# A change to a kernel

A Trainium2 kernel in raw Bass for eight cores. Each change is traced through the code before it is run; then its result is given, and at the end why.

## The kernel

This version passes the check below. Parts that the changes do not touch are left out, as marked.

~~~python
import collections
import numpy as np
import ml_dtypes
import concourse.bass as bass
import concourse.mybir as mybir
from concourse.bass_utils import run_bass_kernel_spmd
F32 = mybir.dt.float32
BF16 = mybir.dt.bfloat16
U32 = mybir.dt.uint32
U16 = mybir.dt.uint16
AF = mybir.ActivationFunctionType
ALU = mybir.AluOpType
# ... lines 13 to 32 left out
SEMS = {
# ... lines 34 to 39 left out
    "zmm": 0, "zev": 0, "tail": 0, "halo": 0, "conv": 0, "xv": 0, "gate": 0, "pmm": 0, "pp": 0,
    "turn": 0, "frac": 0, "abs": 0, "cos": 0, "val": 0, "scan": 0, "carry": 0, "sq": 0,
    "msq": 0, "pe": 0, "ln_m": 0, "rn": 0, "gr": 0, "y": 0,
    "outmm": 0, "mul1": 0, "add1": 0, "sums": 0, "var1": 0, "rstd1": 0, "norm1": 0,
# ... lines 44 to 46 left out
    "d_cs": 0, "d_wp": 2, "d_wv": 0, "proj": 0, "pev": 0, "rotmm": 0, "rt": 0, "rope": 0, "psq": 0,
    "selmm": 0, "nrm": 0, "vones": 0, "vmm": 0, "vev_v": 0, "vev_a": 0, "bnd_v": 0, "bnd_a": 0,
    "bnd_t": 0,
    "d_wm": 0, "d_af": 2, "wset": 0, "wsc": 0, "wex": 0, "wmul": 0, "wpv": 0, "wn": 0,
    "wcp": 0,
    "d_xo": 2, "d_out": 2, "d_wdT": 0, "fset": 0, "un": 0, "ev": 0, "s2": 0, "nm": 0, "red": 0,
# ... lines 53 to 56 left out
class Ctx:
# ... lines 58 to 61 left out
    def din(self, name, shape, dt=F32):
        self.H[name] = self.nc.dram_tensor(name, list(shape), dt, kind="ExternalInput").ap()
    def dout(self, name, shape, dt=F32):
        self.H[name] = self.nc.dram_tensor(name, list(shape), dt, kind="ExternalOutput").ap()
    def dtmp(self, name, shape, dt=F32):
        self.H[name] = self.nc.dram_tensor(name, list(shape), dt, kind="Internal").ap()
    def sbuf(self, name, shape, dt):
        cm = self.nc.sbuf_tensor(name, list(shape), dt)
        h = cm.__enter__()
        self.held.append(cm)
        return h
    def psum(self, name, shape):
        cm = self.nc.psum_tensor(name, list(shape), F32)
        h = cm.__enter__()
        self.held.append(cm)
# ... lines 77 to 79 left out
    def free_to(self, mark):
        while len(self.held) > mark:
            self.held.pop().__exit__(None, None, None)
    def semaphores(self):
        cms, fields = [], []
        def one(name):
            cms.append(self.nc.semaphore(name))
            return cms[-1].__enter__()
        for name, n in SEMS.items():
            fields.append([one(f"{name}{i}") for i in range(n)] if n else one(name))
        self.S = Sems(*fields)
# ... lines 91 to 173 left out
def host_l1_consts():
# ... lines 175 to 186 left out
    for hh in range(2):
        for d in range(16):
            cosf[hh * 64 + d] = np.cos(ang[d % 8])
# ... lines 190 to 264 left out
def front_sync(sy, K):
    S, H = K.S, K.H
    wv = H["L0_ffn_weight"].rearrange("(k n p) d -> k p n d", p=128, n=2)
    xv = H["x0"].rearrange("(k n p) d -> k p n d", p=128, n=2)
    def load_pair(n):
        sy.dma_start(out=K.xt[n % 3][:].rearrange("p (n d) -> p n d", n=2),
                     in_=wv[n] if n < 4 else xv[n - 4]).then_inc(S.d_xt[n % 3], 16)
# ... lines 272 to 313 left out
    it, kind = n // 2, n % 2
# ... lines 315 to 317 left out
def front_gpsimd(gp, K):
    S, H = K.S, K.H
# ... lines 320 to 331 left out
    S = K.S
    ve.tensor_scalar(out=dst, in0=src, scalar1=10.0, scalar2=None, op0=ALU.min).then_inc(S.ht_v)
    ve.wait_ge(S.ht_a, 2 * i + 1)
    ve.tensor_scalar(out=tmp, in0=dst, scalar1=1.0, scalar2=None, op0=ALU.add).then_inc(S.ht_v)
# ... lines 336 to 338 left out
    ve.scalar_tensor_tensor(out=tmp, in0=dst, scalar=-1.0, in1=tmp, op0=ALU.add,
                            op1=ALU.mult).then_inc(S.ht_v)
def half_tanh_scalar(sc, K, i, dst, tmp):
    S = K.S
    sc.wait_ge(S.ht_v, 4 * i + 1)
    sc.activation(dst, dst, AF.Exp, bias=0.0, scale=8.0).then_inc(S.ht_a)
    sc.wait_ge(S.ht_v, 4 * i + 4)
    sc.activation(dst, tmp, AF.Exp, bias=0.0, scale=0.5 * LN2).then_inc(S.ht_a)
def quant(ve, K, m, src, out, f_s, wide, early=None, late=None):
    S, c, qs = K.S, K.vc, K.qs
# ... lines 349 to 353 left out
    ve.tensor_reduce(amax, s3, AX.X, ALU.max, apply_absolute_value=True).then_inc(*c.next())
# ... lines 355 to 361 left out
        ve.tensor_scalar(out=scl, in0=scl, scalar1=0.25, scalar2=1e-30,
                         op0=ALU.mult, op1=ALU.max).then_inc(*c.next())
    else:
        ve.tensor_scalar(out=K.pwq[:], in0=amax, scalar1=0.25, scalar2=None,
                         op0=ALU.mult).then_inc(*c.next())
        ve.tensor_scalar(out=scl, in0=amax, scalar1=f_s, scalar2=1e-30,
                         op0=ALU.mult, op1=ALU.max).then_inc(*c.next())
# ... lines 369 to 380 left out
    ve.tensor_scalar(out=qc[:], in0=qc[:], scalar1=1.0, scalar2=96.0,
                     op0=ALU.max, op1=ALU.mult).then_inc(*c.next())
# ... lines 383 to 389 left out
    ve.tensor_scalar(out=q1[:], in0=q1[:], scalar1=6.0, scalar2=-6.0,
                     op0=ALU.min, op1=ALU.max).then_inc(*c.next())
# ... lines 392 to 396 left out
    S, c, fac, fb, fbh, lst = K.S, K.vc, K.fac, K.fb, K.fbh, K.lst
# ... lines 398 to 400 left out
        ve.tensor_scalar(out=L[:, 4:6], in0=L[:, 0:2], scalar1=-1.0 / D, scalar2=None,
                         op0=ALU.mult).then_inc(S.mom_v)
# ... lines 403 to 405 left out
        ve.scalar_tensor_tensor(out=L[:, 6:8], in0=L[:, 2:4], scalar=1.0 / D, in1=L[:, 6:8],
                                op0=ALU.mult, op1=ALU.subtract).then_inc(S.mom_v)
# ... lines 408 to 431 left out
    ve.tensor_scalar(out=fac[:, 3:4], in0=fac[:, 1:2], scalar1=0.25, scalar2=None, op0=ALU.mult)
# ... lines 433 to 436 left out
        ve.tensor_scalar(out=fb[r:r + 1, :], in0=fb[r:r + 1, :], scalar1=fac[r:r + 1, 2:3],
                         scalar2=None, op0=ALU.mult).then_inc(*c.next())
# ... lines 439 to 455 left out
    S, c, dv3, svec, qa = K.S, K.vc, K.dv3, K.svec, K.qa
# ... lines 457 to 462 left out
    ve.tensor_scalar(out=dv3[:, 0:3], in0=dv3[:, 0:3], scalar1=dv3[:, 3:4], scalar2=None,
                     op0=ALU.mult).then_inc(S.tw_v)
# ... lines 465 to 467 left out
    ve.tensor_scalar(out=K.dv128[:, 3:4], in0=K.dv128[:, 2:3], scalar1=-1.0, scalar2=None,
                     op0=ALU.mult)
    ve.tensor_scalar(out=K.thd[:], in0=K.thd[:], scalar1=float(1.0 / (2 * np.pi)),
                     scalar2=None, op0=ALU.mult)
    for j in range(8):
        ve.tensor_scalar(out=K.wyb[:, j * 128:(j + 1) * 128],
                         in0=K.wy_f[:, j * 128:(j + 1) * 128], scalar1=K.nsr[:, j:j + 1],
                         scalar2=None, op0=ALU.mult)
# ... lines 476 to 479 left out
    ve.tensor_scalar(out=sr_c, in0=sr_z[:, 0:T], scalar1=svec[:, 0:1], scalar2=None,
                     op0=ALU.mult).then_inc(*c.next())
    for tap in range(1, 4):
        ve.wait_ge(*c.last())
        ve.scalar_tensor_tensor(out=sr_c, in0=sr_z[:, tap:T + tap], scalar=svec[:, tap:tap + 1],
                                in1=sr_c, op0=ALU.mult, op1=ALU.add).then_inc(*c.next())
    ve.wait_ge(*c.last())
    ve.tensor_scalar(out=sr_c, in0=sr_c, scalar1=svec[:, 4:5], scalar2=svec[:, 6:7],
                     op0=ALU.add, op1=ALU.mult).then_inc(*c.next())
    ve.wait_ge(*c.last())
    ve.tensor_scalar(out=sr_c, in0=sr_c, scalar1=20.0, scalar2=-20.0, op0=ALU.min,
                     op1=ALU.max).then_inc(*c.next())
# ... lines 492 to 494 left out
    ve.scalar_tensor_tensor(out=sr_c, in0=K.negt, scalar=svec[:, 7:8], in1=sr_c, op0=ALU.mult,
                            op1=ALU.add).then_inc(S.tw_v)
# ... lines 497 to 500 left out
    ve.tensor_scalar(out=sr_d, in0=sr_d, scalar1=1e-4, scalar2=None,
                     op0=ALU.max).then_inc(*c.next())
    ve.wait_ge(*c.last())
    ve.scalar_tensor_tensor(out=sr_d, in0=sr_d, scalar=256.0 * 1e-5, in1=sr_d, op0=ALU.mult,
                            op1=ALU.mult).then_inc(*c.next())
# ... lines 506 to 510 left out
    S, lst, PS = K.S, K.lst, K.PS
# ... lines 512 to 574 left out
    sc.activation(K.sr_c, K.sr_c, AF.Exp, bias=0.0, scale=1.0).then_inc(S.tw_a)
def front_tensor(te, K):
    S, PS, xn_fm = K.S, K.PS, K.xn_fm
# ... lines 578 to 616 left out
NI = 16
def alloc_rec(K):
    K.zr = [K.sbuf(f"zr{i}", (128, W + 4), BF16) for i in TWO]
    K.ztail = K.sbuf("ztail", (128, 16 * 4), BF16)
    K.xv = [K.sbuf(f"xv{i}", (128, W), F32) for i in TWO]
    K.gate = [K.sbuf(f"gate{i}", (128, W), BF16) for i in TWO]
    K.pp = [K.sbuf(f"pp{i}", (128, W), BF16) for i in TWO]
    K.ut = K.sbuf("ut", (128, W), F32)
    K.frac = [K.sbuf(f"frac{i}", (128, W), F32) for i in TWO]
# ... lines 626 to 629 left out
    K.sq = [[K.sbuf(f"sq{r}{i}", (128, W), BF16) for i in TWO] for r in TWO]
    K.carr = K.sbuf("carr", (128, 64), F32)
    K.lst1 = K.sbuf("lst1", (128, 16 * 8), F32)
    K.rn = K.sbuf("rn", (128, W), BF16)
    K.gr = K.sbuf("gr", (128, W), BF16)
# ... lines 635 to 637 left out
    K.sums_x = [(K.sbuf("sgt", (128, D), F32), K.sbuf("xres", (128, D), F32)),
                (K.xv[0], K.xv[1]), (K.frac[0], K.frac[1])]
# ... lines 640 to 649 left out
def next_kind(s):
    it, m = divmod(s, 4)
    return m - 1 if m in (1, 2) and it + 1 < NI else None
def rec_pairs():
    order = [("z", 0), ("c", 0), ("z", 1), ("c", 1), ("p", 0)]
    for s in range(NS):
        it, m = divmod(s, 4)
        if next_kind(s) is not None:
            n = 2 * (it + 1) + next_kind(s)
            order += [("z", n), ("c", n)]
        if m == 2 and it + 1 < NI:
            order.append(("p", it + 1))
        j, q = divmod(s - 35, 4)
        if q == 0 and 0 <= j < 7:
            order.append(("o", j))
# ... lines 665 to 667 left out
def rec_gpsimd(gp, K):
    S, z = K.S, K.zr
    def halo(n):
        h, c, kind = n // 16, n // 2 % 8, n % 2
        fc = c + 8 * kind
        if n >= 2:
            gp.wait_ge(S.conv, n - 1)
        if h == 0:
            gp.memset(z[kind][:, 0:3], 0.0).then_inc(S.halo)
            gp.wait_ge(S.zev, n + 1)
            gp.tensor_copy(K.ztail[:, fc * 4:fc * 4 + 3], z[kind][:, W:W + 3]).then_inc(S.tail)
        else:
            if n == 16:
                gp.wait_ge(S.tail, 16)
            gp.tensor_copy(z[kind][:, 0:3], K.ztail[:, fc * 4:fc * 4 + 3]).then_inc(S.halo)
    def next_weight(n):
        if n + 3 < 2 * NI:
            gp.wait_ge(S.conv, n + 1)
# ... lines 686 to 690 left out
    for s in range(NS):
        it, m = divmod(s, 4)
        if next_kind(s) is not None:
            halo(2 * (it + 1) + next_kind(s))
        if s < 32:
            for r in TWO:
                ci = 2 * s + r
                gp.wait_ge(S.scan, ci + 1)
                gp.tensor_copy(K.carr[:, ci:ci + 1],
                               K.cs[r][s % 2][:, W - 1:W]).then_inc(S.carry)
        if next_kind(s) is not None:
# ... lines 702 to 705 left out
def rec_sync(sy, K):
    S = K.S
    xr = K.H["x0"].rearrange("(n p) d -> n p d", p=128)
    x1v = K.H["x1"].rearrange("(n p) d -> n p d", p=128)
    def load_x(i):
        k, last = out_place(i)
        if k:
            sy.wait_ge(S.frac, 64)
            sy.wait_ge(S.turn, 64)
            sy.wait_ge(S.abs, 64)
        if last is not None:
# ... lines 717 to 722 left out
    def turn(i):
# ... lines 724 to 729 left out
    for s in range(NS):
# ... lines 731 to 735 left out
        if q == 2 and 0 <= j < 8:
            turn(j)
# ... lines 738 to 742 left out
    for i in range(8, 18):
# ... lines 744 to 747 left out
        if i > 8:
            turn(i - 2)
# ... lines 750 to 752 left out
def rec_tensor(te, K):
    S, PS, xn_fm, wz, zr, kexp = K.S, K.PS, K.xn_fm, K.wz, K.zr, K.kexp
    order = rec_pairs()
    at = {key: i for i, key in enumerate(order)}
    freed = {"z": lambda n: (S.zev, n + 1),
             "c": lambda n: (S.gate if n % 2 else S.xv, n // 2 + 1),
             "p": lambda it: (S.pp, it + 1), "o": lambda j: (S.mul1, j + 1)}
# ... lines 760 to 775 left out
    def project_conv(n):
# ... lines 777 to 785 left out
        mm.then_inc(S.conv)
# ... lines 787 to 794 left out
    def contract(s):
        it, m = divmod(s, 4)
# ... lines 797 to 804 left out
        te.wait_ge(S.sq, s + 1)
        for r in TWO:
            for s2 in TWO:
                mm = te.matmul(K.PM[:, s2 * 512:(s2 + 1) * 512], K.bones[:],
                               K.sq[r][k][:, s2 * 512:(s2 + 1) * 512],
# ... lines 810 to 822 left out
        il = i % 8
        te.wait_ge(S.y, 8 * (i // 8) + 8)
        for s in TWO:
            for c in range(8):
                mm = te.matmul(P[:, s * 512:(s + 1) * 512],
                               y_of(K, i // 8, c)[:, il * 128:(il + 1) * 128],
                               K.wout[:, c * D + s * 512:c * D + s * 512 + 512],
                               start=(c == 0), stop=(c == 7))
        mm.then_inc(S.outmm)
    for n in TWO:
        project_z(n)
        project_conv(n)
    poly(0)
    for s in range(NS):
        it, m = divmod(s, 4)
        kind = next_kind(s)
        if kind is not None:
            project_z(2 * (it + 1) + kind)
        if s > 0:
            contract(s - 1)
        if kind is not None:
            project_conv(2 * (it + 1) + kind)
        if m == 2 and it + 1 < NI:
            poly(it + 1)
        j, q = divmod(s - 35, 4)
        if q == 0 and 0 <= j < 7:
            P = pair("o", j)
            if j == 0:
                te.wait_ge(S.d_wout, 16)
            project_out(j, P)
    contract(NS - 1)
    project_out(7, pair("o", 7))
    last = at["o", 7]
    for i in range(8, 16):
        if i >= 12:
            te.wait_ge(S.mul1, i - 3)
        elif i >= 10:
            te.wait_ge(*((S.y, 16) if i == 10 else (S.ln_m, 16)))
        else:
            was, k = order[last] if last % 2 == i % 4 else order[last - 1]
            te.wait_ge(*freed[was](k))
        project_out(i, PS[:, (i % 4) * 1024:(i % 4 + 1) * 1024])
def rec_scalar(sc, K):
    S, xv, frac, sqd = K.S, K.xv, K.frac, K.sqd
    at = {key: i for i, key in enumerate(rec_pairs())}
# ... lines 868 to 876 stand in the diff
    def conv_out(n):
        it, kind = n // 2, n % 2
        b, fc = it % 2, it % 8 + 8 * kind
# ... lines 880 to 906 stand in the diff
            sc.wait_ge(*sqd_free.pop())
        sc.activation(sqd[:], frac[k][:], AF.Abs, bias=0.0, scale=1.0).then_inc(S.abs)
# ... lines 909 to 915 stand in the diff
            sc.wait_ge(S.pe, s - 1)
        sc.wait_ge(S.scan, 2 * s + 2)
        sc.activation(K.sq[0][k][:], K.cs[0][k][:], AF.Square, bias=0.0, scale=1.0)
# ... lines 919 to 927 stand in the diff
        sc.activation(K.rn[:], sqd[:], AF.Exp, bias=0.0, scale=-0.5).then_inc(S.rn)
# ... lines 929 to 935 stand in the diff
        sc.wait_ge(*K.ac.last())
        sc.activation(sqd[:], g[:], AF.Square, bias=0.0, scale=1.0,
                      accum_out=L[:, 1:2]).then_inc(S.sums)
        sqd_free.append((S.sums, i + 1))
    def inv_std(i):
        L = K.lst1[:, i * 8:(i + 1) * 8]
        sc.wait_ge(S.var1, i + 1)
        sc.activation(L[:, 4:5], L[:, 3:4], AF.Ln, bias=K.epst[:, 0:1],
                      scale=1.0).then_inc(*K.ac.next())
        sc.wait_ge(*K.ac.last())
        sc.activation(L[:, 5:6], L[:, 4:5], AF.Exp, bias=0.0, scale=-0.5).then_inc(S.rstd1)
    for n in TWO:
        z_in(n)
        conv_out(n)
    turn(0)
    sincos(0)
    turn(1)
    for s in range(NS):
        it, m = divmod(s, 4)
        kind = next_kind(s)
        if s > 0:
            squares(s - 1)
        if m == 1 and it > 0:
            scale_of(it - 1)
            if 0 <= it - 9 < 8:
                inv_std(it - 9)
        if kind is not None:
            z_in(2 * (it + 1) + kind)
        if s + 1 < NS:
            sincos(s + 1)
        if s + 2 < NS:
            turn(s + 2)
        if kind is not None:
            conv_out(2 * (it + 1) + kind)
        j, q = divmod(s - 35, 4)
        if q == 1 and 0 <= j < 8:
            sums(j)
    squares(NS - 1)
    scale_of(NI - 1)
    sums(7)
    for i in range(8, 18):
        if i < 16:
            sums(i)
        if i < 17:
            inv_std(i - 1)
def rec_vector(ve, K):
    S, c_, PS, dv, ut, frac, xv = K.S, K.vc, K.PS, K.dv128, K.ut, K.frac, K.xv
    at = {key: i for i, key in enumerate(rec_pairs())}
    def poly(it):
        b = it % 2
        ve.wait_ge(S.xv, it + 1)
        ve.tensor_scalar(out=ut[:], in0=xv[b][:], scalar1=dv[:, 3:4], scalar2=dv[:, 1:2],
                         op0=ALU.mult, op1=ALU.add).then_inc(*c_.next())
        ve.wait_ge(*c_.last())
        ve.tensor_tensor(ut[:], xv[b][:], ut[:], ALU.mult).then_inc(*c_.next())
        ve.wait_ge(S.pmm, it + 1)
        ve.wait_ge(*c_.last())
        ve.scalar_tensor_tensor(out=K.pp[b][:], in0=ut[:], scalar=dv[:, 0:1],
                                in1=pair_of(K, at["p", it]), op0=ALU.add,
                                op1=ALU.mult).then_inc(S.pp)
    def whole(s):
        ve.wait_ge(S.turn, s + 1)
        ve.tensor_scalar(out=frac[s % 2][:], in0=frac[s % 2][:], scalar1=MAGIC, scalar2=None,
                         op0=ALU.subtract).then_inc(*c_.next())
    def rest(s, n):
        it, m = divmod(s, 4)
        c, b = it % 8, it % 2
        ve.wait_ge(S.v_chain, n)
        ve.scalar_tensor_tensor(out=frac[s % 2][:], in0=xv[b][:],
                                scalar=K.thd[:, c * 4 + m:c * 4 + m + 1], in1=frac[s % 2][:],
                                op0=ALU.mult, op1=ALU.subtract).then_inc(S.frac)
# ... lines 1007 to 1013 stand in the diff
        ve.tensor_tensor(K.vr[r][:], K.pp[it % 2][:], (K.sn if r else K.cn)[s % 2][:],
                         ALU.mult).then_inc(S.val)
# ... lines 1016 to 1048 stand in the diff
        ve.wait_ge(S.d_x[k], 16 * d_x_count(i))
        ve.wait_ge(S.mul1, i + 1)
        ve.tensor_tensor(g[:], g[:], x[:], ALU.add).then_inc(S.add1)
    def moments(i):
        L = K.lst1[:, i * 8:(i + 1) * 8]
        ve.wait_ge(S.sums, i + 1)
        ve.tensor_scalar(out=L[:, 2:3], in0=L[:, 0:1], scalar1=-1.0 / D, scalar2=None,
                         op0=ALU.mult).then_inc(*c_.next())
        ve.wait_ge(*c_.last())
        ve.tensor_tensor(L[:, 3:4], L[:, 2:3], L[:, 2:3], ALU.mult).then_inc(*c_.next())
        ve.wait_ge(*c_.last())
        ve.scalar_tensor_tensor(out=L[:, 3:4], in0=L[:, 1:2], scalar=1.0 / D, in1=L[:, 3:4],
                                op0=ALU.mult, op1=ALU.subtract).then_inc(S.var1)
    def normalize(i):
        g, L = K.sums_x[out_place(i)[0]][0], K.lst1[:, i * 8:(i + 1) * 8]
        ve.wait_ge(S.rstd1, i + 1)
        ve.tensor_scalar(out=K.g0[:, i * D:(i + 1) * D], in0=g[:], scalar1=L[:, 2:3],
                         scalar2=L[:, 5:6], op0=ALU.add, op1=ALU.mult).then_inc(S.norm1)
    poly(0)
    whole(0)
    rest(0, c_.n)
    for s in range(NS):
        it, m = divmod(s, 4)
        nxt = s + 1 < NS
        values(s, 0)
        if nxt:
            whole(s + 1)
        n = c_.n
        values(s, 1)
        if nxt:
            rest(s + 1, n)
        scan(s, 0)
        if m == 1 and it > 0:
            finish_y(it - 1)
        scan(s, 1)
        if m == 2 and it + 1 < NI:
            poly(it + 1)
        j, q = divmod(s - 35, 4)
        if q == 0 and 0 <= j < 7:
            out(j, pair_of(K, at["o", j]))
        if q == 1 and 0 <= j < 8:
            moments(j)
        if q == 2 and 0 <= j < 8:
            normalize(j)
    out(7, pair_of(K, at["o", 7]))
    finish_y(NI - 1)
# ... lines 1095 to 1137 left out
def moe_sync(sy, K):
    S, H = K.S, K.H
# ... lines 1140 to 1158 left out
def moe_gpsimd(gp, K):
    S, H = K.S, K.H
# ... lines 1161 to 1173 left out
    S, PS, X = K.S, K.PS, K.xn_fm
# ... lines 1175 to 1220 left out
    S, PS = K.S, K.PS
# ... lines 1222 to 1234 left out
    S, c, PS, um = K.S, K.vc, K.PS, K.um
# ... lines 1236 to 1286 left out
                for r in (0, 32):
                    ve.tensor_copy(b[r:r + 1, :],
                                   K.bf_f[r:r + 1, k * 1024:(k + 1) * 1024]).then_inc(*c.next())
                ve.wait_ge(*c.last())
                ve.tensor_tensor(b[32:33, :], K.bf_f[32:33, k * 1024:(k + 1) * 1024],
                                 b[32:33, :], ALU.subtract).then_inc(S.bias1)
def alloc_attn(K):
    K.A3 = K.sbuf("A3", (128, 3 * 3072), BF16)
    K.wp = [K.wgu0[:, i * 1024:(i + 1) * 1024] for i in TWO]
    K.raw = [K.wgu0[:, 2048 + i * 1024:3072 + i * 1024] for i in TWO]
def alloc_proj(K):
    K.cosf = K.sbuf("cosf", (128, T), BF16)
    K.sinf = K.sbuf("sinf", (128, T), BF16)
    K.wv = K.RK[:, 0:8192]
    K.rtt = K.sbuf("rtt", (128, 1024), BF16)
def wp_chunk(n):
    return n if n < 16 else 16 + (n - 16) // 2 + 8 * (n % 2 == 0)
def load_wp(gp, K, n):
    gp.dma_start(out=K.wp[n % 2], in_=K.H["l1_wproj"][wp_chunk(n)]).then_inc(K.S.d_wp[n % 2], 16)
def proj_gpsimd(gp, K):
    S = K.S
    gp.wait_ge(S.umm, 32)
    gp.wait_ge(S.inter, 32)
    load_wp(gp, K, 0)
    load_wp(gp, K, 1)
    gp.wait_ge(S.down, 16)
    for s in TWO:
        gp.dma_start(out=K.wv[:, s * 4096:(s + 1) * 4096],
                     in_=K.H["l1_wv"][s]).then_inc(S.d_wv, 16)
    for oc in range(16):
        gp.wait_ge(S.proj, 2 * oc + 2)
        load_wp(gp, K, oc + 2)
def proj_sync(sy, K):
    S, H = K.S, K.H
    sy.wait_ge(S.umm, 32)
    sy.wait_ge(S.inter, 32)
    sy.dma_start(out=K.cosf[:], in_=H["c_cosf"][:, :]).then_inc(S.d_cs, 16)
    sy.dma_start(out=K.sinf[:], in_=H["c_sinf"][:, :]).then_inc(S.d_cs, 16)
def value_evicted(e, K, i):
    e.wait_ge(K.S.vev_a if i % 2 else K.S.vev_v, i // 2 + 1)
def proj_tensor(te, K):
    S, PS, X = K.S, K.PS, K.xn_fm
    def project(n):
        oc, hf, b = n // 2, n % 2, n % 2
        if hf == 0:
# ... lines 1332 to 1339 stand in the diff
                mm = te.matmul(PS[:, b * 1024 + s * 512:b * 1024 + (s + 1) * 512],
                               K.wp[oc % 2][:, dc * 128:(dc + 1) * 128], X[:, o:o + 512],
                               start=(dc == 0), stop=(dc == 7))
        mm.then_inc(S.proj)
    def turn(n):
        te.wait_ge(S.pev, n + 1)
        if n > 0:
            te.wait_ge(S.rt, n)
        for s in TWO:
            mm = te.matmul(PS[:, 2048 + s * 512:2560 + s * 512], K.rot[:],
                           K.raw[n % 2][:, s * 512:(s + 1) * 512], start=True, stop=True)
        mm.then_inc(S.rotmm)
    def norm(n):
        p = n // 2 % 8
        te.wait_ge(S.psq, n + 1)
        if n > 0:
            te.wait_ge(S.nrm, n)
        for s in TWO:
            mm = te.matmul(PS[0:16, 3072 + s * 512:3584 + s * 512],
                           K.sel[:, p * 16:(p + 1) * 16], K.sqr[n % 2][:, s * 512:(s + 1) * 512],
                           start=True, stop=True)
        mm.then_inc(S.selmm)
    def projections(n0):
        for n in range(n0, n0 + 16):
            project(n)
            if n - n0 >= 2:
                norm(n - 2)
            if n - n0 >= 1:
                turn(n - 1)
        norm(n0 + 14)
        turn(n0 + 15)
        norm(n0 + 15)
    te.wait_ge(S.d_l1c, 16 * len(SMALL_L1))
    te.wait_ge(S.l1init, 1)
    te.wait_ge(S.silu1, 16)
    projections(0)
    te.wait_ge(S.d_wv, 32)
    te.wait_ge(S.bias1, 2)
    for i in range(NT):
# ... lines 1379 to 1386 stand in the diff
            for dc in range(8):
                mm = te.matmul(o, X[:, dc * T + i * 128:dc * T + (i + 1) * 128],
                               K.wv[:, s * 4096 + dc * 512:s * 4096 + (dc + 1) * 512],
                               start=False, stop=(dc == 7))
        mm.then_inc(S.vmm)
    projections(16)
    te.wait_ge(S.bnd_v, 2)
    te.matmul(PS[:, 3072:3088], K.ones16[:], K.dg16[:], start=True, stop=True).then_inc(S.bnd_t)
def rope_place(K, n):
    oc, hf = n // 2, n % 2
    dst = K.RQ if oc < 8 else K.RK
    return dst[:, (oc % 8) * T + hf * 1024:(oc % 8) * T + (hf + 1) * 1024]
def proj_scalar(sc, K):
# ... lines 1400 to 1413 stand in the diff
    def projections(n0):
        for n in range(n0, n0 + 16):
            evict(n)
            if n > n0:
                square(n - 1)
        square(n0 + 15)
    sc.wait_ge(S.d_l1c, 16 * len(SMALL_L1))
    sc.wait_ge(S.umm, 32)
    sc.wait_ge(S.inter, 32)
    projections(0)
    sc.wait_ge(S.vones, 1)
    for i in range(1, NT, 2):
        b = i % 2
        sc.wait_ge(S.vmm, i + 1)
        sc.activation(bass.AP(K.RV, i * 1040, [[NT * 1040, 128], [65, 16], [1, 64]]),
                      PS[:, b * 1024:(b + 1) * 1024].rearrange("p (h d) -> p h d", d=64),
                      AF.Identity, bias=0.0, scale=1.0).then_inc(S.vev_a)
    projections(16)
    nm = K.nmb
    sc.wait_ge(S.bnd_v, 1)
    sc.activation(nm[:, 3:4], nm[:, 2:3], AF.Ln, bias=0.0, scale=1.0).then_inc(S.bnd_a)
    sc.wait_ge(S.bnd_a, 1)
    sc.activation(nm[:, 4:5], nm[:, 3:4], AF.Exp, bias=K.ln8[:, 0:1], scale=0.5).then_inc(S.bnd_a)
def proj_vector(ve, K):
    S, PS, c = K.S, K.PS, K.vc
# ... lines 1439 to 1446 stand in the diff
        ve.tensor_tensor(raw, raw, K.cosf[:, hf * 1024:(hf + 1) * 1024],
                         ALU.mult).then_inc(*c.next())
        ve.wait_ge(*c.last())
        ve.tensor_tensor(rope_place(K, n), raw, K.rtt[:], ALU.add).then_inc(S.rope)
    def norm(n):
        p, hf = n // 2 % 8, n % 2
        col = 16 * (n // 16) + 2 * p + hf
        ve.wait_ge(S.selmm, n + 1)
        ve.tensor_reduce(K.mx[:, col:col + 1], PS[0:16, 3072:4096], AX.X, ALU.max).then_inc(S.nrm)
    def projections(n0):
        for n in range(n0, n0 + 16):
            if n - n0 >= 2:
                norm(n - 2)
            if n - n0 >= 1:
                rope(n - 1)
        norm(n0 + 14)
        rope(n0 + 15)
        norm(n0 + 15)
    ve.wait_ge(S.down, 16)
    ve.wait_ge(S.d_cs, 32)
    projections(0)
    ve.memset(bass.AP(K.RV, 64, [[NT * 1040, 128], [65, NT * 16], [1, 1]]), 1.0).then_inc(S.vones)
    for i in range(0, NT, 2):
        b = i % 2
        ve.wait_ge(S.vmm, i + 1)
        ve.tensor_copy(bass.AP(K.RV, i * 1040, [[NT * 1040, 128], [65, 16], [1, 64]]),
                       PS[:, b * 1024:(b + 1) * 1024].rearrange("p (h d) -> p h d", d=64)
                       ).then_inc(S.vev_v)
    ve.wait_ge(S.vev_a, 8)
    projections(16)
    nm = K.nmb
    ve.wait_ge(S.nrm, 32)
    ve.tensor_reduce(nm[:, 0:1], K.mx[:, 0:16], AX.X, ALU.max)
    ve.tensor_reduce(nm[:, 1:2], K.mx[:, 16:32], AX.X, ALU.max).then_inc(*c.next())
    ve.wait_ge(*c.last())
    ve.tensor_tensor(nm[:, 2:3], nm[:, 0:1], nm[:, 1:2], ALU.mult).then_inc(S.bnd_v)
    ve.wait_ge(S.bnd_a, 2)
    ve.tensor_scalar(out=K.dg16[:], in0=K.eye16[:], scalar1=nm[:, 4:5], scalar2=-1.0,
                     op0=ALU.mult, op1=ALU.mult).then_inc(S.bnd_v)
    ve.wait_ge(S.bnd_t, 1)
    ve.tensor_copy(K.negb1[:], PS[:, 3072:3088])
GROUPS = [(0, 6), (6, 12), (12, 16)]
NG = 48
def alloc_win(K):
    K.wmask = K.xn_fm[:, 15360:15360 + 864]
    K.pw = [K.sbuf(f"pw{i}", (128, 6 * 256), BF16) for i in range(3)]
    K.rw = [K.sbuf(f"rw{i}", (128, 6), F32) for i in TWO]
def a3(K, p, o):
    return (K.xn_fm, p * 3072 + o, XW) if p < 5 else (K.A3, (p - 5) * 3072 + o, 9216)
def win_sync(sy, K):
    S = K.S
    sy.dma_start(out=K.wmask, in_=K.H["c_wmask"][:, :]).then_inc(S.d_wm, 16)
    for p in range(8):
        for hf in TWO:
            sy.wait_ge(S.wcp, 4 * p + 2 * hf + 2)
            sy.dma_start_transpose(
                K.RQ[:, p * T + hf * 1024:p * T + (hf + 1) * 1024].rearrange(
                    "p (i q) -> p i q", q=128),
                K.raw[hf].rearrange("p (i q) -> p i q", q=128)).then_inc(S.d_af[hf], 16)
def win_gpsimd(gp, K):
    S = K.S
    for p in range(8):
        ten, o, w = a3(K, p, 0)
        if p > 0:
            gp.wait_ge(S.d_af[0], 16 * p)
            gp.wait_ge(S.d_af[1], 16 * p)
        gp.wait_ge(S.wn, 6 * p + 6)
        for hf in TWO:
            for r in TWO:
                gp.tensor_copy(
                    bass.AP(K.wgu0, 2048 + hf * 1024 + r * 64, [[4096, 128], [128, 8], [1, 64]]),
                    bass.AP(ten, o + hf * 1536 + r * 128, [[w, 128], [192, 8], [1, 64]])
                ).then_inc(S.wcp)
def win_tensor(te, K):
    S, PS, RK, RQ = K.S, K.PS, K.RK, K.RQ
# ... lines 1522 to 1529 stand in the diff
            mm = te.matmul(PS[:, o:o + w], RK[r:r + 64, p * T + j * 128:p * T + (j + 1) * 128],
                           RQ[r:r + 64, p * T + j * 128:p * T + j * 128 + w],
                           start=True, stop=True, tile_position=(r, 0))
        if j1 == 16:
            mm = te.matmul(PS[:, o + 128:o + 144],
                           RK[r:r + 64, p * T + 15 * 128:p * T + 16 * 128],
                           RQ[r:r + 64, p * T + 15 * 128:p * T + 15 * 128 + 16],
                           start=True, stop=True, tile_position=(r, 0))
        mm.then_inc(S.wsc)
    def values(n):
        h, (j0, j1) = n // 3, GROUPS[n % 3]
        b = n % 2
        ob = 2048 + 512 * b
        if n >= 2:
            te.wait_ge(S.wn, n - 1)
        te.wait_ge(S.wmul, n + 1)
        for j in range(j0, j1):
            o = ob + (j - j0) * 65
            mm = te.matmul(PS[:, o:o + 65],
                           K.pw[n % 3][:, (j - j0) * 256:(j - j0) * 256 + 128],
                           K.RV[:, j * 1040 + h * 65:j * 1040 + (h + 1) * 65],
                           start=True, stop=(j == 0))
            if j > 0:
                src = (K.pw[n % 3][:, (j - j0) * 256 - 128:(j - j0) * 256] if j > j0
                       else K.pw[(n - 1) % 3][:, 5 * 256 + 128:6 * 256])
                mm = te.matmul(PS[:, o:o + 65], src,
                               K.RV[:, (j - 1) * 1040 + h * 65:(j - 1) * 1040 + (h + 1) * 65],
                               start=False, stop=True)
        mm.then_inc(S.wpv)
    scores(0)
    for n in range(NG):
        if n + 1 < NG:
            scores(n + 1)
        values(n)
def win_scalar(sc, K):
    S, PS = K.S, K.PS
    sc.wait_ge(S.wset, 1)
    for n in range(NG):
        h, (j0, j1) = n // 3, GROUPS[n % 3]
        b, k = n % 2, j1 - j0
        if n >= 3:
            sc.wait_ge(S.wpv, n - 1)
        sc.wait_ge(S.wsc, n + 1)
        for c0, nb, nj in ((0, 2, 3),) if k == 6 else ((0, 1, 3), (3, 1, 1)):
            i = sc.activation(
# ... lines 1575 to 1578 left out
        i.then_inc(S.wex)
def win_vector(ve, K):
    S, PS = K.S, K.PS
    def mask(n):
# ... lines 1583 to 1585 left out
        ve.wait_ge(S.wex, n + 1)
# ... lines 1587 to 1615 left out
STEPS = ([(p, b, k2) for p in range(8) for b in (3, 2) for k2 in range(2 * b + 2)]
         + [(p, b, k2) for b in (0, 1) for p in range(8) for k2 in range(2 * b + 2)])
HALVES = {114 + 45 * j // 23: ((12, 8, 0)[j // 8] + j // 2 % 4, j % 2) for j in range(24)}
def alloc_full(K):
    K.pt = [K.sbuf(f"pt{i}", (128, 1024), BF16)[:] for i in TWO] + K.raw
    K.pt.append(K.xn_fm[:, 15360:16384])
# ... lines 1622 to 1639 left out
def full_plan():
    ring = [("u", u) for u in range(10)] + [("b", 0)]
    dense, done = [], []
    for s, (p, b, k2) in enumerate(STEPS):
        u = unit_of(s)
        if u is not None and u <= 64:
            ring.append(("u", u))
        if s in HALVES:
            ring.append(("d", len(dense)))
            dense.append(HALVES[s])
        ring += [("s", 2 * s), ("s", 2 * s + 1)]
        if u is not None and u % 8 == 1 and u > 9:
            ring.append(("b", u // 8 - 1))
        if k2 == 2 * b + 1:
            done.append((b, p))
    for i in range(8):
        for s in TWO:
            if (i, s) not in dense:
                ring.append(("d", len(dense)))
                dense.append((i, s))
    return ring, dense, done
def blocks_of(b, k2):
    blocks, o = [], 0
    for kt in (2 * k2, 2 * k2 + 1):
# ... lines 1664 to 1667 left out
        blocks.append((kt, off, w, o))
        o += w
    return blocks, o
def full_sync(sy, K):
    S, H = K.S, K.H
# ... lines 1673 to 1679 left out
            if n >= 2:
                sy.wait_ge(S.dadd, 2 * (n - 2) + 2)
            sy.dma_start(out=K.xo[n % 2], in_=x1v[i]).then_inc(S.d_xo[n % 2], 16)
        else:
            sy.wait_ge(S.dadd, j + 1)
            sy.dma_start(out=outv[i], in_=K.yo[n % 2]).then_inc(S.d_out[n % 2], 16)
    sy.wait_ge(S.d_out[0], 16 * 8)
    sy.wait_ge(S.d_out[1], 16 * 8)
def full_gpsimd(gp, K):
    S = K.S
    for n in range(16, 30):
        gp.wait_ge(S.un, 4 * (n - 16) + 4)
        load_wp(gp, K, n + 2)
    gp.wait_ge(S.un, 64)
    gp.dma_start(out=K.wdT, in_=K.H["l1_wdT"][:, :]).then_inc(S.d_wdT, 16)
def full_tensor(te, K):
    S, PS, RQ, QA, KA = K.S, K.PS, K.RQ, K.QA, K.KA
    ring, dense_order, done = full_plan()
    at = {key: i for i, key in enumerate(ring)}
    freed = {"u": lambda u: (S.red, u) if u else (S.ev, 1), "b": lambda p: (S.nb2, p + 1),
             "s": lambda n: (S.ex, n + 1), "d": lambda j: (S.dmul, j + 1)}
    def bank(kind, n):
        i = at[kind, n]
        if i >= NB:
            was, k = ring[i - NB]
            te.wait_ge(*freed[was](k))
        return (i % NB) * 1024
    def unit(u):
        n = 16 + u // 4
        o = bank("u", u)
        if u < 64:
            if u % 4 == 0:
                te.wait_ge(S.d_wp[n % 2], 16 * (n // 2 + 1))
            for dc in range(8):
                mm = te.matmul(PS[:, o:o + 512], K.wp[n % 2][:, dc * 128:(dc + 1) * 128],
                               RQ[:, dc * T + (u % 4) * 512:dc * T + (u % 4 + 1) * 512],
                               start=(dc == 0), stop=(dc == 7))
            mm.then_inc(S.un)
        if u > 0:
            te.wait_ge(S.s2, u)
            te.matmul(PS[:, o + 512:o + 1024], K.hb[:], K.sq2[(u - 1) % 2][:], start=True,
                      stop=True).then_inc(S.nm)
    def bound(p):
        o = bank("b", p)
        te.wait_ge(S.nb, p + 1)
# ... lines 1725 to 1732 stand in the diff
                a = base[r] + o
                mm = te.matmul(PS[:, a:a + w],
                               KA[64 * r:64 * r + 64, p * T + kt * 128:p * T + (kt + 1) * 128],
                               QA[64 * r:64 * r + 64,
                                  p * T + b * 512 + off:p * T + b * 512 + off + w],
                               start=True, stop=True, tile_position=(64 * r, 0))
                if last:
                    mm.then_inc(S.sc)
    def weigh(s, r):
        p, b, k2 = STEPS[s]
        ob, g = 3072 + 512 * r, (2 * s + r) % NPT
        if diagonal(s) is None:
            te.wait_ge(S.ex, 2 * s + r + 1)
        else:
            te.wait_ge(S.cm, 2 * diagonal(s) + r + 1)
        for kt, off, w, o in blocks_of(b, k2)[0]:
            ten, a, _ = a3(K, p, kt * 192 + r * 64)
            if kt == 0 and done.index((b, p)) > 0:
                te.wait_ge(S.bank, 2 * (done.index((b, p)) - 1) + r + 1)
            mm = te.matmul(PS[:, ob + off:ob + off + w], ten[:, a:a + 128],
                           K.pt[g][:, o:o + w], start=(kt == 0), stop=(kt == 4 * b + 3))
        mm.then_inc(S.pv)
    def dense(j):
        i, s = dense_order[j]
        b, c = i // 4, i % 4
        o = bank("d", j)
        if j == 0:
            te.wait_ge(S.d_wdT, 16)
        te.wait_ge(S.fin, done.index((b, 7)) + 1)
        te.matmul(PS[:, o:o + 512], K.ones64b[:], K.bdh[:, s * 512:(s + 1) * 512], start=True,
                  stop=False)
        for p in range(8):
            a = p * T + b * 512 + c * 128
            mm = te.matmul(PS[:, o:o + 512], QA[:, a:a + 128],
                           K.wdT[:, p * 1024 + s * 512:p * 1024 + (s + 1) * 512],
                           start=False, stop=(p == 7))
        mm.then_inc(S.dmm)
    for hf in TWO:
        te.wait_ge(S.d_af[hf], 16 * 8)
    te.wait_ge(S.wn, NG)
    te.wait_ge(S.fset, 1)
    for u in range(10):
        unit(u)
    bound(0)
    n = 0
    for s in range(len(STEPS)):
        u = unit_of(s)
        if u is not None and u <= 64:
            unit(u)
        if s in HALVES:
            dense(n)
            n += 1
        scores(s)
        if u is not None and u % 8 == 1 and u > 9:
            bound(u // 8 - 1)
        if s > 0:
            weigh(s - 1, 0)
            weigh(s - 1, 1)
    weigh(len(STEPS) - 1, 0)
    weigh(len(STEPS) - 1, 1)
    for j in range(n, 32):
        dense(j)
def diagonal(s):
    if not masked(s):
        return None
    return sum(masked(n) for n in range(s))
def masked(s):
    _, b, k2 = STEPS[s]
    return 2 * k2 >= 4 * b
def full_scalar(sc, K):
    S, PS = K.S, K.PS
    ring, _, done = full_plan()
# ... lines 1805 to 1811 stand in the diff
    def bound(p):
        nbt = K.nbt
        sc.wait_ge(S.nb_v, p + 1)
        sc.activation(nbt[:, 3:4], nbt[:, 2:3], AF.Ln, bias=0.0, scale=1.0).then_inc(*K.ac.next())
        sc.wait_ge(*K.ac.last())
        sc.activation(nbt[:, 4:5], nbt[:, 3:4], AF.Exp, bias=0.0, scale=0.5).then_inc(S.nb_a)
    def exps(s):
        p, b, k2 = STEPS[s]
        _, width = blocks_of(b, k2)
        for r in TWO:
            n = 2 * s + r
            o = (at["s", n] % NB) * 1024
            if n >= NPT:
                sc.wait_ge(S.pv, n - NPT + 1)
            if r == 0 and k2 == 0:
                sc.wait_ge(S.nb2, p + 1)
            sc.wait_ge(S.sc, n + 1)
            sc.activation(K.pt[n % NPT][:, 0:width], PS[:, o:o + width], AF.Exp,
                          bias=K.negb2[:, 2 * p + r:2 * p + r + 1], scale=0.125).then_inc(S.ex)
    def finish(s, r):
        p, b, _ = STEPS[s]
# ... lines 1833 to 1839 stand in the diff
                      scale=1.0).then_inc(S.bank)
        if r == 1:
            sc.wait_ge(S.bank, 2 * f + 2)
            sc.activation(K.rf[q][:], K.rf[q][:], AF.Exp, bias=0.0, scale=-1.0).then_inc(S.rx)
    sc.wait_ge(S.fset, 1)
    for k in TWO:
        sc.wait_ge(S.d_af[k], 16 * 8)
    for u in range(10):
        square(u)
        if u == 8:
            bound(0)
    for s in range(len(STEPS)):
        u = unit_of(s)
        exps(s)
        if u is not None and u < 64:
            square(u)
        if u is not None and u % 8 == 0:
            bound(u // 8 - 1)
        if s > 0 and finishes(s - 1):
            finish(s - 1, 0)
            finish(s - 1, 1)
    finish(len(STEPS) - 1, 0)
    finish(len(STEPS) - 1, 1)
def finishes(s):
    _, b, k2 = STEPS[s]
    return k2 == 2 * b + 1
def unit_place(K, u):
    p, j = divmod(u, 8)
    t = p * T + (u % 4) * 512
    return (K.KA if j < 4 else K.QA)[:, t:t + 512]
def full_vector(ve, K):
    S, PS, c = K.S, K.PS, K.vc
    nbt, nmx, hb, half2 = K.nbt, K.nmx, K.hb, K.half2
    ring, dense_order, done = full_plan()
    at = {key: i for i, key in enumerate(ring)}
    def bank(kind, n):
        return (at[kind, n] % NB) * 1024
    def unit(u):
        o = bank("u", u)
        n = 16 + u // 4
        if u < 64:
            ve.wait_ge(S.un, u + 1)
            ve.tensor_scalar(out=unit_place(K, u), in0=PS[:, o:o + 512],
                             scalar1=K.bproj[:, wp_chunk(n):wp_chunk(n) + 1], scalar2=None,
                             op0=ALU.add).then_inc(S.ev)
        if u > 0:
            k = ((u - 1) // 8 % 2) * 8 + (u - 1) % 8
            ve.wait_ge(S.nm, u)
            ve.tensor_reduce(nmx[:, k:k + 1], PS[:, o + 512:o + 1024], AX.X,
                             ALU.max).then_inc(S.red)
    def bound_1(p):
        a = (p % 2) * 8
        ve.wait_ge(S.red, 8 * p + 8)
        ve.tensor_reduce(nbt[:, 0:1], nmx[:, a:a + 4], AX.X, ALU.max)
        ve.tensor_reduce(nbt[:, 1:2], nmx[:, a + 4:a + 8], AX.X, ALU.max).then_inc(*c.next())
        ve.wait_ge(*c.last())
        ve.tensor_tensor(nbt[:, 2:3], nbt[:, 0:1], nbt[:, 1:2], ALU.mult).then_inc(S.nb_v)
        ve.wait_ge(S.nb_a, p + 1)
        ve.tensor_scalar(out=nbt[:, 6:8], in0=half2[:], scalar1=nbt[:, 4:5],
                         scalar2=-0.125 / 64.0, op0=ALU.mult, op1=ALU.mult).then_inc(S.nb)
    def bound_2(p):
        o = bank("b", p)
        ve.wait_ge(S.nb_t, p + 1)
        ve.tensor_copy(K.negb2[:, 2 * p:2 * p + 2], PS[:, o:o + 2]).then_inc(S.nb2)
    def masks(s):
        _, b, k2 = STEPS[s]
        for r in TWO:
            n = 2 * s + r
            ve.wait_ge(S.ex, n + 1)
            for _, _, _, o in blocks_of(b, k2)[0]:
                i = ve.tensor_tensor(K.pt[n % NPT][:, o:o + 128], K.pt[n % NPT][:, o:o + 128],
                                     K.cmask[:], ALU.mult)
            i.then_inc(S.cm)
    def copies(s, r):
# ... lines 1914 to 1920 stand in the diff
    def scale(f):
        b, p = done[f]
        ve.wait_ge(S.rx, f + 1)
        ve.tensor_tensor(K.QA[:, p * T + b * 512:p * T + (b + 1) * 512], K.nf[f % 2][:],
                         K.rf[f % 2][:], ALU.mult).then_inc(S.fin)
    def dense(j):
        i, s = dense_order[j]
        n = j // 2
        y, x, o = K.yo[n % 2], K.xo[n % 2], bank("d", j)
        if n >= 2 and s == 0:
            ve.wait_ge(S.d_out[n % 2], 16 * (n // 2))
        if j == 0:
            ve.wait_ge(S.un, 64)
        ve.wait_ge(S.dmm, j + 1)
        ve.tensor_tensor(y[:, s * 512:(s + 1) * 512], PS[:, o:o + 512],
                         K.g0[:, i * D + s * 512:i * D + (s + 1) * 512], ALU.mult).then_inc(S.dmul)
        if s == 0:
            ve.wait_ge(S.d_xo[n % 2], 16 * (n // 2 + 1))
        ve.wait_ge(S.dmul, j + 1)
        ve.tensor_tensor(y[:, s * 512:(s + 1) * 512], y[:, s * 512:(s + 1) * 512],
                         x[:, s * 512:(s + 1) * 512], ALU.add).then_inc(S.dadd)
    for k in TWO:
        ve.wait_ge(S.d_af[k], 16 * 8)
    ve.wait_ge(S.wpv, NG)
    ve.memset(hb[:], 0.0)
    ve.memset(half2[:], 0.0).then_inc(*c.next())
    ve.wait_ge(*c.last())
    for r in TWO:
        ve.memset(half2[r * 64:r * 64 + 64, r:r + 1], 1.0)
        ve.memset(hb[r * 64:r * 64 + 64, r * 64:r * 64 + 64], 1.0)
    ve.memset(K.onesf, 1.0).then_inc(S.fset)
    for u in range(10):
        unit(u)
        if u == 8:
            bound_1(0)
    bound_2(0)
    n = 0
    for s in range(len(STEPS)):
        u = unit_of(s)
        if u is not None and u <= 64:
            unit(u)
        if s in HALVES:
            dense(n)
            n += 1
        if masked(s):
# ... lines 1966 to 1968 left out
        if u is not None and u % 8 == 0:
            bound_1(u // 8 - 1)
        if u is not None and u % 8 == 1 and u > 9:
# ... lines 1972 to 2097 left out
def kernel(**inputs):
# ... lines 2099 to 2107 left out
    for c in range(8):
        m = dict(base)
        m["x0"] = np.ascontiguousarray(x[c])
        in_maps.append(m)
# ... lines 2112 to 2114 left out
~~~

## The check

Each version is built for the chip and then run in the instruction-level simulator with its race detector on. The run must end, and the outputs must be finite and agree with the reference within bounds. A version can fail by a data race, a semaphore race, a deadlock, NaN or inf, wrong values, a read of memory that it has not written, or a refusal by the build. The simulator fills memory that was never written with NaN and refuses most reads of bytes that still belong to an earlier tile.

## Change 1, to the kernel above

~~~diff
--- before.py
+++ after.py
@@ -868,9 +868,8 @@
     sqd_free = []
     def z_in(n):
         z = K.zr[n % 2]
-        if n >= 2:
-            sc.wait_ge(S.conv, n - 1)
-            sc.wait_ge(S.tail, min(n - 1, 16))
+        if 2 <= n <= 17:
+            sc.wait_ge(S.tail, n - 1)
         sc.wait_ge(S.zmm, n + 1)
         sc.activation(z[:, 3:W + 3], pair_of(K, at["z", n]), AF.Identity, bias=0.0,
                       scale=1.0).then_inc(S.zev)
@@ -880,36 +879,29 @@
         bias = K.bconv[:, fc:fc + 1]
         P = pair_of(K, at["c", n])
         if kind == 0:
-            if it >= 2:
-                sc.wait_ge(S.frac, 4 * (it - 1))
             sc.wait_ge(S.conv, n + 1)
             sc.activation(xv[b][:], P, AF.Identity, bias=bias, scale=1.0).then_inc(S.xv)
         else:
-            if it >= 2:
-                sc.wait_ge(S.gr, it - 1)
             sc.wait_ge(S.conv, n + 1)
             sc.activation(K.gate[b][:], P, AF.Silu, bias=bias, scale=1.0).then_inc(S.gate)
     def turn(s):
         it, m = divmod(s, 4)
         c, b = it % 8, it % 2
-        sc.wait_ge(S.xv, it + 1)
-        if s >= 2:
-            sc.wait_ge(S.abs, s - 1)
+        if m == 0:
+            sc.wait_ge(S.xv, it + 1)
         sc.activation(frac[s % 2][:], xv[b][:], AF.Identity, bias=K.magic[:, 0:1],
                       scale=K.thd[:, c * 4 + m:c * 4 + m + 1]).then_inc(S.turn)
     def sincos(s):
         k = s % 2
-        if s >= 2:
-            sc.wait_ge(S.val, 2 * (s - 2) + 2)
         sc.wait_ge(S.frac, s + 1)
         sc.activation(K.sn[k][:], frac[k][:], AF.Sin, bias=0.0, scale=TWO_PI)
-        if sqd_free:
-            sc.wait_ge(*sqd_free.pop())
+        if sqd_free and sqd_free[-1][0] is not S.cos:
+            sc.wait_ge(*sqd_free[-1])
         sc.activation(sqd[:], frac[k][:], AF.Abs, bias=0.0, scale=1.0).then_inc(S.abs)
         sc.wait_ge(S.abs, s + 1)
         sc.activation(K.cn[k][:], sqd[:], AF.Sin, bias=K.halfpi[:, 0:1],
                       scale=-TWO_PI).then_inc(S.cos)
-        sqd_free.append((S.cos, s + 1))
+        sqd_free[:] = [(S.cos, s + 1)]
     def squares(s):
         k = s % 2
         if s >= 2:
@@ -919,24 +911,22 @@
         sc.activation(K.sq[1][k][:], K.cs[1][k][:], AF.Square, bias=0.0,
                       scale=1.0).then_inc(S.sq)
     def scale_of(it):
-        if it > 0:
-            sc.wait_ge(S.gr, it)
-        sc.wait_ge(*sqd_free.pop())
+        sc.wait_ge(*sqd_free[-1])
         sc.wait_ge(S.msq, it + 1)
         sc.activation(sqd[:], K.PM, AF.Ln, bias=0.0, scale=1.0 / 256.0).then_inc(S.ln_m)
         sc.wait_ge(S.ln_m, it + 1)
         sc.activation(K.rn[:], sqd[:], AF.Exp, bias=0.0, scale=-0.5).then_inc(S.rn)
-        sqd_free.append((S.rn, it + 1))
+        sqd_free[:] = [(S.rn, it + 1)]
     def sums(i):
         g, L = K.sums_x[out_place(i)[0]][0], K.lst1[:, i * 8:(i + 1) * 8]
-        sc.wait_ge(*sqd_free.pop())
+        sc.wait_ge(*sqd_free[-1])
         sc.wait_ge(S.add1, i + 1)
         sc.activation(sqd[:], g[:], AF.Identity, bias=0.0, scale=1.0,
                       accum_out=L[:, 0:1]).then_inc(*K.ac.next())
         sc.wait_ge(*K.ac.last())
         sc.activation(sqd[:], g[:], AF.Square, bias=0.0, scale=1.0,
                       accum_out=L[:, 1:2]).then_inc(S.sums)
-        sqd_free.append((S.sums, i + 1))
+        sqd_free[:] = [(S.sums, i + 1)]
     def inv_std(i):
         L = K.lst1[:, i * 8:(i + 1) * 8]
         sc.wait_ge(S.var1, i + 1)
@@ -1007,7 +997,8 @@
     def values(s, r):
         it = s // 4
         if r == 0:
-            ve.wait_ge(S.pp, it + 1)
+            if s % 4 == 0:
+                ve.wait_ge(S.pp, it + 1)
             ve.wait_ge(S.cos, s + 1)
         if s > 0:
             ve.wait_ge(S.scan, 2 * s - 1 + r)
@@ -1016,33 +1007,29 @@
     def scan(s, r):
         k = s % 2
         ci = 2 * (s % 32) + r
-        if s >= 2:
+        if s >= 2 and r == 0:
             ve.wait_ge(S.pe, s - 1)
-            ve.wait_ge(S.sq, s - 1)
-            ve.wait_ge(S.carry, min(2 * (s - 2) + 2, 64))
+            if s < 34:
+                ve.wait_ge(S.carry, 2 * (s - 2) + 2)
         ve.wait_ge(S.val, 2 * s + r + 1)
         ve.tensor_tensor_scan(K.cs[r][k][:], K.vr[r][:], K.vr[r][:],
                               0.0 if s < 32 else K.carr[:, ci:ci + 1], ALU.add,
                               ALU.bypass).then_inc(S.scan)
     def finish_y(it):
         h, c, b = it // 8, it % 8, it % 2
-        ve.wait_ge(S.gate, it + 1)
         ve.wait_ge(S.rn, it + 1)
         ve.tensor_tensor(K.gr[:], K.gate[b][:], K.rn[:], ALU.mult).then_inc(S.gr)
         if h == 1 and c > 1:
             ve.wait_ge(S.d_tp[(c - 2) % 4], 16 * ((c - 2) // 4 + 1))
-        ve.wait_ge(S.pe, 4 * it + 4)
+        if it + 1 == NI:
+            ve.wait_ge(S.pe, 4 * it + 4)
         ve.wait_ge(S.gr, it + 1)
         ve.tensor_tensor(y_of(K, h, c), K.PY, K.gr[:], ALU.mult).then_inc(S.y)
     def out(i, P):
         k, last = out_place(i)
         g, x = K.sums_x[k]
-        if k:
-            ve.wait_ge(S.turn, 64)
-            ve.wait_ge(S.abs, 64)
         if last is not None:
             ve.wait_ge(S.d_x1[k], 16 * (d_x_count(i) - 1))
-            ve.wait_ge(S.sums, last + 1)
             ve.wait_ge(S.norm1, last + 1)
         ve.wait_ge(S.outmm, i + 1)
         ve.tensor_tensor(g[:], P, K.g0[:, i * D:(i + 1) * D], ALU.mult).then_inc(S.mul1)
@@ -1332,8 +1319,6 @@
             te.wait_ge(S.d_wp[oc % 2], 16 * (oc // 2 + 1))
         if n in (16, 17):
             value_evicted(te, K, n - 2)
-        elif n >= 2:
-            te.wait_ge(S.pev, n - 1)
         for s in TWO:
             for dc in range(8):
                 o = dc * T + hf * 1024 + s * 512
@@ -1379,8 +1364,6 @@
         b = i % 2
         if i >= 2:
             value_evicted(te, K, i - 2)
-        else:
-            te.wait_ge(S.pev, 15 + i)
         for s in TWO:
             o = PS[:, b * 1024 + s * 512:b * 1024 + (s + 1) * 512]
             te.matmul(o, K.ones64b[:], K.bvh[:, s * 512:(s + 1) * 512], start=True, stop=False)
@@ -1400,14 +1383,10 @@
     S, PS = K.S, K.PS
     def evict(n):
         b = n % 2
-        if n >= 2:
-            sc.wait_ge(S.rope, n - 1)
         sc.wait_ge(S.proj, n + 1)
         sc.activation(K.raw[b], PS[:, b * 1024:(b + 1) * 1024], AF.Identity,
                       bias=K.bproj[:, n // 2:n // 2 + 1], scale=1.0).then_inc(S.pev)
     def square(n):
-        if n >= 2:
-            sc.wait_ge(S.selmm, n - 1)
         sc.wait_ge(S.rope, n + 1)
         sc.activation(K.sqr[n % 2][:], rope_place(K, n), AF.Square, bias=0.0,
                       scale=1.0).then_inc(S.psq)
@@ -1439,8 +1418,6 @@
     def rope(n):
         hf, b = n % 2, n % 2
         raw = K.raw[b]
-        if n > 0:
-            ve.wait_ge(S.rope, n)
         ve.wait_ge(S.rotmm, n + 1)
         ve.tensor_tensor(K.rtt[:], PS[:, 2048:3072], K.sinf[:, hf * 1024:(hf + 1) * 1024],
                          ALU.mult).then_inc(S.rt)
@@ -1522,8 +1499,6 @@
     def scores(n):
         h, (j0, j1) = n // 3, GROUPS[n % 3]
         p, r, b = h // 2, (h % 2) * 64, n % 2
-        if n >= 2:
-            te.wait_ge(S.wex, n - 1)
         for j in range(j0, j1):
             w = 144 if j < 15 else 128
             o = b * 1024 + ((j - j0) // 3) * 512 + ((j - j0) % 3) * 144
@@ -1725,8 +1700,6 @@
         te.matmul(PS[:, o:o + 2], K.onesf, K.nbt[:, 6:8], start=True, stop=True).then_inc(S.nb_t)
     def scores(s):
         p, b, k2 = STEPS[s]
-        if k2 == 0:
-            te.wait_ge(S.ev, 8 * p + 8)
         base = [bank("s", 2 * s), bank("s", 2 * s + 1)]
         for last, (kt, off, w, o) in enumerate(blocks_of(b, k2)[0]):
             for r in TWO:
@@ -1805,7 +1778,7 @@
     at = {key: i for i, key in enumerate(ring)}
     def square(u):
         dst = unit_place(K, u)
-        if u >= 2:
+        if 2 <= u < 10:
             sc.wait_ge(S.nm, u - 1)
         sc.wait_ge(S.ev, u + 1)
         sc.activation(K.sq2[u % 2][:], dst, AF.Square, bias=0.0, scale=1.0).then_inc(S.s2)
@@ -1833,7 +1806,7 @@
         f = done.index((b, p))
         q, ob = f % 2, 3072 + 512 * r
         n0, d0 = (0, 64) if r == 0 else (64, 0)
-        if f >= 2:
+        if f >= 2 and r == 0:
             sc.wait_ge(S.fin, f - 1)
         sc.wait_ge(S.nfc, 2 * f + r + 1)
         sc.activation(K.rf[q][n0:n0 + 64, :], PS[d0:d0 + 64, ob:ob + 512], AF.Ln, bias=0.0,
@@ -1914,7 +1887,7 @@
         p, b, _ = STEPS[s]
         f = done.index((b, p))
         n0, ob = 64 * r, 3072 + 512 * r
-        if f >= 2:
+        if f >= 2 and r == 0:
             ve.wait_ge(S.fin, f - 1)
         ve.wait_ge(S.pv, 2 * s + r + 1)
         ve.tensor_copy(K.nf[f % 2][n0:n0 + 64, :], PS[n0:n0 + 64, ob:ob + 512]).then_inc(S.nfc)
~~~

### Trace

1. The hunks, in diff order.
 - `z_in`: drops `conv`; `tail` only for 2..17 (buffer `zr`).
 - `conv_out`: drops `frac` and `gr` (`xv`, `gate`).
 - `turn`: `xv` only at m==0; drops `abs` (`frac`).
 - `sincos`: drops `val` (`sn`, `cn`); the `sqd` wait is skipped when the last user is `S.cos`.
 - - `scale_of`: drops `gr`; in `scale_of` and `sums` the list holds one entry and is no longer popped.
 - `values`, `scan`: `pp` at s%4==0; `pe` and `carry` only at r==0; drops `sq`.
 - `finish_y`: drops `gate`; `pe` only for the last.
 - `out`: drops `turn`, `abs`, `sums`.
 - Projection: drops `pev`, `rope` (ACT and DVE) and `selmm`.
 - `win_tensor` scores: drops `wex`. Full scores: drops `ev`.
 - `square(u)`: `nm` only below 10. `finish`, `copies`: `fin` only at r==0.
 No operand, address or allocation changes. Every edit removes or narrows a wait, so no new deadlock can arise; the question each time is whether another wait already implies the removed one.

2. `z_in(n)` overwrites `zr[n % 2]`, read by conv n-2 on PE. It still waits `zmm` n+1. On PE, `project_z(n)` follows `project_conv(n-1)`: the prologue runs z0, c0, z1, c1, and each later s runs z then conv. The Trainium skill's TensorE page says matmuls start and complete in program order, so `zmm` n+1 implies conv n-2 finished. Tail copies: n=2 waits 1, n=16 waits 15, n=17 waits 16. From n=18 the old wait was 16, already met on this queue. Covered.

3. `conv_out(2*it)` for it≥2 overwrites `xv[b]`; the old need was `frac` ≥ 4(it-1). It runs at s=4(it-1)+1, after `sincos(s+1)`, which waits `frac` ≥ 4(it-1)+3. For it=2: need 4, obtained 7. `poly(it-2)` lies earlier on DVE. The turns that read `xv` are implied too, since `whole` waits `turn`. Covered.
 The gate half runs at s=4(it-1)+2. `finish_y(it-2)` stands at DVE step 4(it-1)+1, before `scan(s,1)`, and itself waits `gr`. ACT's `squares(s-1)` waits `scan` for both halves of that step, so `gr` is complete. For it=2: `squares(5)` waits scan 12, and `finish_y(0)` precedes that scan. Covered.

4. `turn(s)`: `xv` is monotone and its m==0 turn comes first, so m=1..3 inherit that wait. Could it overwrite `frac[s % 2]` under `sincos(s-2)`? That call itself contains `sc.wait_ge(S.abs, s + 1)`, that is `abs` ≥ s-1 for call s-2, and the Sin stands before the Abs on strict FIFO ACT. Covered.

5. `sincos(s+1)` overwrites `sn`, `cn` read by `values(s-1)`. It waits `frac` s+2, the increment of `rest(s+1)`, issued after `values(s,1)` and after `scan(s-1,1)`, whose `ve.wait_ge(S.val, 2 * s + r + 1)` forces val 2(s-1)+2. For sincos(2): frac 3 comes after scan(0,1), which waited val 2. Covered.
 Is `sqd` unguarded when the last entry is `cos`? Abs(s+1) writes `sqd` while the Sin of s might still read it. `frac` s+2 comes after `values(s,0)`, which waits `cos` s+1. So that Sin is complete. For the first repeat, sincos(1): frac 2 follows values(0,0), cos 1. If the last user is `rn` or `sums`, the wait remains.

6. `scale_of` and `sums` wait on `sqd_free[-1]`, never empty because `sincos(0)` fills it. `scale_of(it)` overwrites `rn`, read by `finish_y(it-1)` at DVE s=4it+1. `scale_of(it)` runs at s=4(it+1)+1 after `squares(4(it+1))`, whose scan wait is later on DVE. The last, `scale_of(15)`, follows `squares(63)`, while `finish_y(14)` sits at step 61. Covered.

7. `values`: `pp` it+1 is awaited at s=4it and holds for the next three steps.
 `scan` overwrites `cs[r][k]`. `carry` runs s=2: 2, s=32: 62, s=33: 64; from 34 the old bound was 64, already observed. The r==0 wait counts both halves. Is `sq` implied by `pe`? `contract` waits `sq` s+1 before its PM matmuls. The increment of `pe` is in left-out lines. The unchanged `sc.wait_ge(S.pe, s - 1)` before Square overwrites `sq[k]` is a printed guard of those PM reads, so the passing kernel likely depends on `pe` following them. Then `pe` s-1 implies `sq` s-1. Closed by that dependency rather than by the increment line itself.

8. `finish_y(it)` sits at s=4(it+1)+1 between `scan(s,0)` and `scan(s,1)`. `scan(s,0)` waits `pe` ≥ s-1 = 4it+4, exactly the removed bound; it=0: s=5, pe 4. it=15 runs after the loop and keeps its explicit 64. Would narrowing `pe` to r==0 lose it? No: the r==0 scan is the one before. Gate: `rn` it+1 on ACT is issued far after gate(it), and ACT is FIFO. Covered.

9. `out` with nonzero k writes `xv` or `frac`. `out_place` is left out. With the old wait `turn` 64, a nonzero k inside the loop (s≤59) would have hung, because DVE must still issue `rest` for later turns; so such calls come after the loop. There `whole(63)` has waited `turn` 64 and `values(63,0)` has waited `cos` 64, which ACT issues only after `abs` 64. `norm1` last+1 implies `rstd1`, `var1` and `sums` of last. Covered.

10. Projection.
 - `project(n)`, n≥2 in a group: the preceding iteration issued `turn(n-2)`, which waits `pev` n-1. n=16 and 17 keep `value_evicted`; n=18 has turn(16), pev 17. The value matmuls i=0, 1 needed 15, 16; turn(15) waited 16.
 - `evict(n)` needed `rope` n-1; `square(n-2)` ran before it and waits exactly that. n=16, 17 follow `square(15)`, rope 16. `rope` itself waits `rotmm`, so the PE read of `raw` is over.
 - `square(n)` needed `selmm` n-1; it waits `rope` n+1, hence `rotmm` n+1, and PE issues `norm(n-1)` before `turn(n)`.
 - `rope(n)` rewrites the single `rtt`, still read by the final add of rope n-1. DVE issues `norm(n-1)` first, waiting `selmm` n, which needs `psq` n, which needs `rope` n. At n=15, norm(14) supplies it; at n=16, norm(15) does. Covered.

11. Window scores(n) overwrites PSUM read by the exp of n-2. PE has already passed `values(n-2)`, waiting `wmul` n-1, and `mask(n-2)` waits `wex` n-1. The `wmul` increment is left out, but values(n) uses it as the signal for the masked tile. scores(2) follows values(0): wmul 1, wex 1. Covered.

12. Full scores(p, k2=0) needed `ev` 8p+8. `unit_of` is left out. For p=0, unit(9) waits `s2` 9, thus ev 9. For later p, ACT's `exps` at the first step of p waits `nb2` p+1, which needs ACT's own `bound(p)`, issued at the earlier step with u=8p+8; otherwise the kernel above would hang. PE issues `unit(8p+8)` at that same earlier step, waiting `s2` 8p+8, and `square` waits `ev`. p=7 uses u=64, which PE handles. The b=0,1 steps come later. Covered.

13. `square(u)` for u≥10: `ev` u+1 needs `un` u+1, issued on PE after unit(u-1)'s `nm` matmul, so `nm` u-1 holds. `finish` and `copies`: `fin` is monotone and the `nfc` counts 2f+r+1 put r=0 first, so r=1 inherits the wait.

14. Every removed wait is implied by another chain. The riskiest access is the write of `rtt` in `rope(n)` with its direct wait gone, closed by `ve.wait_ge(S.selmm, n + 1)` in the preceding `norm`. Residual doubt lies in the left-out `pe` increment. The forecast is that the version passes.

Verdict before the run: it passes the check (chance of passing: 92 in 100).

### Result

The version passed the check. It also gave the right result on a Trainium2 chip.

## Why change 1 passed

A near version failed with a data race:

~~~text
RaceCondition: Single-core race (core 0)
WRITE(cs00) without proper synchronization with prior op READ(cs00) which is PE instruction #394, but this WRITE is only synchronized with PE instructions through #387.
Prior Instruction I-842 :  PE Matmult out=[dt.float32@PS_set+2048:[[4096, 128], [1, 512]]] in=[dt.bfloat16@cs00_set:[[1024, 128], [1, 512]], dt.bfloat16@wyb_set:[[1024, 128], [1, 128]]] start_tensor_calc=True stop_tensor_calc=False tile_size=(128, 128) tile_position=(0, 0) 
[cut]
~~~

From that version to this one (the hunks that bear on the fault; 3 others are left out):

~~~diff
--- before.py
+++ after.py
@@ -1008,6 +1008,8 @@
         k = s % 2
         ci = 2 * (s % 32) + r
-        if 2 <= s < 34 and r == 0:
-            ve.wait_ge(S.carry, 2 * (s - 2) + 2)
+        if s >= 2 and r == 0:
+            ve.wait_ge(S.pe, s - 1)
+            if s < 34:
+                ve.wait_ge(S.carry, 2 * (s - 2) + 2)
         ve.wait_ge(S.val, 2 * s + r + 1)
         ve.tensor_tensor_scan(K.cs[r][k][:], K.vr[r][:], K.vr[r][:],
@@ -1020,4 +1022,6 @@
         if h == 1 and c > 1:
             ve.wait_ge(S.d_tp[(c - 2) % 4], 16 * ((c - 2) // 4 + 1))
+        if it + 1 == NI:
+            ve.wait_ge(S.pe, 4 * it + 4)
         ve.wait_ge(S.gr, it + 1)
         ve.tensor_tensor(y_of(K, h, c), K.PY, K.gr[:], ALU.mult).then_inc(S.y)
~~~

The riskiest place is `scan(s, 0)`, which overwrites `cs[0][s % 2]` while the PE may still read the result of step s-2. The line that holds is `ve.wait_ge(S.pe, s - 1)`, kept for r == 0 with s >= 2; r == 1 follows on the same queue. Without it, the `carry` wait covers Pool's copy and `S.val` covers the product that feeds the scan, but neither covers the PE read that the message reports.

The near version shows this. Its `scan` kept the `carry` wait and had no `pe` wait, and the message reports a write to `cs00` against PE instruction #394, a matmul reading `cs00` and `wyb`, with the write ordered only through PE #387. The writer's line is not named; `scan` with r = 0 and even s is the only printed writer. Which s it was is not stated.

The same `pe` wait also replaces the one removed from `finish_y`: at s = 4it+5, `scan(s, 0)` waits for 4it+4, and the last call, after the loop, has its own explicit wait. The deciding rule, that a rewrite must be ordered after the reads of each reading engine, directly or through another chain, comes from the message and the code. The near version on a chip: not run.

The trace in hindsight. Steps 7 and 8 decided it. Step 7 leaned on the left-out `pe` increment for the dropped `sq` wait, but printed lines close that too: `values(s, 0)` waits `cos` s+1, and ACT, a strict FIFO by the Trainium skill's PSUM page, issues `squares(s-2)` before `sincos(s)`. For the PE read, the `pe` increment stays unprinted; the pass settles that doubt for the simulator. Step 9 rested on the left-out `out_place`, step 11 on the left-out `wmul` increment, step 12 on the left-out `unit_of`; each argued from a printed wait, and the pass supports them.

To carry over. When waits before a buffer's rewrite are thinned, list each engine that reads the old contents and find a remaining wait for each; here Pool's `carry` said nothing about the PE's read of `cs`.
